# A change to a kernel

A Trainium2 kernel in raw Bass. Each change is traced through the code before it is run; then its result is given, and at the end why.

## The inputs

From the reference program:

~~~python
kernel_name = 'mk_xattn_ffn_d1_seqx_r2_a49de9'
~~~

The reference program's inputs, by name, type and shape:

~~~text
x: float32 [2, 2048, 512]
ctx_768: float32 [2, 77, 384]
L0_xattn_Wq: float32 [512, 512]
L0_xattn_Wk: float32 [384, 512]
L0_xattn_Wv: float32 [384, 512]
L0_xattn_Wo: float32 [512, 512]
L0_xattn_bo: float32 [512]
L0_ffn_gate_w: float32 [8, 512]
L0_ffn_w1: float32 [8, 512, 2048]
L0_ffn_w2: float32 [8, 2048, 512]
~~~

## The kernel

This version passes the check below. Parts that the changes do not touch are left out, as marked.

~~~python
import concourse.bass as bass
from concourse import mybir
from concourse.alu_op_type import AluOpType as ALU
from contextlib import ExitStack
import math
F32 = mybir.dt.float32
F32R = mybir.dt.float32r
BF16 = mybir.dt.bfloat16
U32 = mybir.dt.uint32
ACT = mybir.ActivationFunctionType
AX = mybir.AxisListType
P = 128
B, S, D = 2, 2048, 512
H, HD = 8, 64
J, CK = 77, 384
E, F = 8, 2048
CAP = 2 * S // E
KD, KC, KF = D // P, CK // P, F // P
# ... lines 19 to 22 left out
CH = [(c * P, min(P, HJ - c * P)) for c in range(-(-HJ // P))]
NCH = len(CH)
WC = NCH * P
TPB = 2
NT = S // P
NBLK = B * NT // TPB
COLS = B * E
CT = CAP // P
EPS = 1e-5
CAND = 3
ROUNDS = 15
# ... lines 34 to 36 left out
def xattn_expert_choice(nc, x, ctx, wq, wk, wv, wo, bo, gate_w, w1, w2, out):
# ... lines 38 to 43 left out
    with top:
# ... lines 45 to 113 left out
        ps = top.enter_context(nc.psum_tensor("ps", [P, 8, 512], F32))
# ... lines 115 to 130 left out
        G, GF = 4, KF // 4
# ... lines 132 to 135 left out
        BH = put("BH", 66560, [P, B, NCH, 2 * OC], F32R)
        BL = put("BL", 87360, [P, B, NCH, 2 * OC], F32R)
# ... lines 138 to 166 left out
        folds = [(kind, b, c) for kind, n in (("A", KD), ("B", NCH)) for b in range(B) for c in range(n)]
# ... lines 168 to 181 left out
        d_xn2 = [sem(f"d_xn2{i}") for i in range(2)]
        (v_st1, v_mv1, g_ve1, g_rs1, g_nb1, a_xn, p_xT, a_xTh, v_xTl, p_s, v_nmax, a_exp, v_rec, g_prob,
         p_tails, p_pT, a_tails, v_tails, a_pTh, v_pTl, p_o, v_x1, v_lg, g_nm2, a_sq2, g_var2, g_ve2, g_rs2, g_nb2, a_xn2, g_ring,
         g_sd, v_gmax, v_gsub, a_gexp, v_grec, v_gate) = (sem(n) for n in (
             "v_st1 v_mv1 g_ve1 g_rs1 g_nb1 a_xn p_xT a_xTh v_xTl p_s v_nmax a_exp v_rec g_prob "
             "p_tails p_pT a_tails v_tails a_pTh v_pTl p_o v_x1 v_lg g_nm2 a_sq2 g_var2 g_ve2 g_rs2 g_nb2 a_xn2 g_ring "
# ... lines 188 to 325 left out
        def act_fold(act, n):
            act.wait_ge(p_fold, n + 1)
            src, hi, _ = fold_bufs(n)
            nc.scalar.activation(hi, src, ACT.Copy).then_inc(e_hi, 1)
        def dve_fold(dve, n):
            dve.wait_ge(e_hi, n + 1)
            src, hi, lo = fold_bufs(n)
            nc.vector.tensor_tensor(lo, src, hi.bitcast(F32), ALU.subtract).then_inc(e_lo, 1)
        def act_setup(act):
# ... lines 335 to 337 left out
            for b in range(B):
                nc.scalar.activation(gate_cols(AH, b), gate_w_cols(), ACT.Copy).then_inc(e_gw, 1)
            for t in range(0, KD, 2):
                act.wait_ge(p_wqT, t + 1)
                nc.scalar.activation(wqT[:, t, :], ps[:, WQ_BANKS[t], :], ACT.Copy).then_inc(e_wqT[0], 1)
            for n in range(NA):
                act_fold(act, n)
                if n in (1, 3):
                    act.wait_ge(p_woT, n // 2 + 1)
                    nc.scalar.activation(woT[:, n - 1, :], ps[:, 6, :], ACT.Copy).then_inc(e_woT, 1)
        def dve_setup(dve):
# ... lines 349 to 357 left out
            nc.vector.tensor_scalar(gw_sb[:], gw_sb[:], gw_mean[:], None, ALU.subtract).then_inc(e_gcen, 1)
# ... lines 359 to 375 left out
            for m, (dst, step, bank) in enumerate(((kx, 0, 2), (vx, PAIR, 2))):
# ... lines 377 to 390 left out
                if m == 0:
                    dve_xTl(dve, 0)
                    dve.wait_ge(e_gw, B)
                    for b in range(B):
                        nc.vector.tensor_tensor(gate_cols(AL, b), gate_w_cols(), gate_cols(AH, b).bitcast(F32),
                                                ALU.subtract).then_inc(e_gwl, 1)
# ... lines 397 to 410 left out
        block_pTh = put("pTh", 108160, [P, TPB, NCH, P], F32R)
        block_pTl = put("pTl", 113280, [P, TPB, NCH, P], F32R)
        last_pTh = put("last_pTh", 151552, [P, TPB, NCH, P], F32R)
        last_pTl = put("last_pTl", 156672, [P, TPB, NCH, P], F32R)
# ... lines 415 to 421 left out
        LOOP = (4, NBLK // B)
        def steps(eng, body):
            for i in range(FIRST, LOOP[0]):
                body(i, i % 2, i // 2, lambda n: 0 <= n < NBLK)
            with eng.Fori(LOOP[0] // 2, LOOP[1] // 2, 1) as k:
                for u in range(2):
                    body(2 * k + u, u, k, lambda n: True)
            for i in range(LOOP[1], LAST + 1):
                body(i, i % 2, i // 2, lambda n: 0 <= n < NBLK)
        def transposed(i, has):
# ... lines 432 to 437 stand in the diff
            return ps[:, 2 * t:2 * t + 2, HALF:SC]
        def out_halves(t):
            return ps[:, 4 + 2 * t:6 + 2 * t, 0:D // 2]
        def gate_out_at(t):
            return ps[:, 4 + 2 * t:6 + 2 * t, D // 2:OC]
        def x_banks(n):
            return ps[:, 6:8, :] if isinstance(n, int) and n == 0 else ps[:, 0:2, :]
        (s_init, s_bits, s_cand, s_hit, s_cnt, s_tot, s_kept, s_thr, s_link, s_mask, s_before, s_placed,
         s_vals, h_hot, h_used, h_found, h_fsum, h_idx) = (sem(n) for n in (
             "s_init s_bits s_cand s_hit s_cnt s_tot s_kept s_thr s_link s_mask s_before s_placed "
             "s_vals h_hot h_used h_found h_fsum h_idx").split())
        SLOTS = 3
        GATED = NBLK // B + 1
        CHOICE = GATED + ROUNDS // SLOTS
        def at(i, n):
            return isinstance(i, int) and i == n
        def probs_at(i):
            return (last_pTh, last_pTl) if at(i, NBLK) else (block_pTh, block_pTl)
# ... lines 456 to 533 left out
        def dve_places(dve, b, m):
# ... lines 535 to 538 left out
            link(nc.vector.tensor_tensor(run2[:], run[:], sums.rearrange("p (c t) -> p c t", t=NT), ALU.subtract))
# ... lines 540 to 549 left out
        def dve_gate_parts(b):
            prob = probs[:, b]
            link(nc.vector.tensor_copy(gp[0][:], prob))
            link(nc.vector.tensor_tensor(rest1[:], prob, gp[0][:], ALU.subtract))
            link(nc.vector.tensor_copy(gp[1][:], rest1[:]))
            link(nc.vector.tensor_tensor(rest2[:], rest1[:], gp[1][:], ALU.subtract))
# ... lines 556 to 567 left out
        def dve_vals(b, e0, e1):
            n0, n1 = e0 * NT, e1 * NT
            shape = [P, n1 - n0, CT]
            def each(t):
                return t.unsqueeze(2).broadcast_to(shape)
            quarters = inq[:].rearrange("p c t q -> p (c t) q")[:, n0:n1, :]
            link(nc.vector.tensor_tensor(quarters, each(quarter[:].rearrange("p c t -> p (c t)")[:, n0:n1]),
                                         quarter_iota[:].unsqueeze(1).broadcast_to(shape), ALU.is_equal))
            numbers = [part_iota[:].broadcast_to([P, n1 - n0]), tile_iota[:, b].rearrange("p e t -> p (e t)")[:, n0:n1],
                       *(g[:].rearrange("p c t -> p (c t)")[:, n0:n1] for g in gp)]
            for v, number in enumerate(numbers):
                last = nc.vector.tensor_tensor(vals[:, b, e0:e1, :, v, :].rearrange("p c t q -> p (c t) q"),
                                               quarters, each(number), ALU.mult)
            last.then_inc(s_vals, 1)
# ... lines 582 to 598 left out
        def dve_found(dve, m, bank):
            c = LOOKUPS[m]
            dve.wait_ge(h_used, m + 1)
            nc.vector.tensor_copy(found[:].rearrange("p v q -> p (v q)"), choice(bank)[3]).then_inc(h_found, 1)
            dve.wait_ge(h_found, m + 1)
            nc.vector.tensor_tensor(fsum[:], found[:, 2, :], found[:, 3, :], ALU.add).then_inc(h_fsum, 1)
            nc.vector.scalar_tensor_tensor(out=flat_idx[:, bass.ds(c * CT, CT)], in0=found[:, 1, :], scalar=float(P),
                                           in1=found[:, 0, :], op0=ALU.mult, op1=ALU.add)
            dve.wait_ge(h_fsum, m + 1)
            nc.vector.tensor_tensor(flat_gate[:, bass.ds(c * CT, CT)], fsum[:], found[:, 4, :],
                                    ALU.add).then_inc(h_idx, 1)
        PLAIN = (0, 1, E, E + 1)
        NPE = len(PLAIN) // B
        LOOKUPS = PLAIN + tuple(b * E + e for e in range(NPE, E) for b in range(B))
        f_raw = [sem(f"f_raw{i}") for i in range(2)]
        (f_w1h, f_w2h, f_w1l, f_w2l, f_up, f_gelu, f_hh, f_h, f_down, f_out, f_tr, f_eTh, f_eTl, f_ya, f_yd, f_rows,
# ... lines 615 to 628 left out
        def sp_attention(sp):
            def step(i, u, has):
# ... lines 631 to 634 left out
                if has(i - 2):
# ... lines 636 to 639 left out
                    sp.dma_start(to2, XN2[:, u]).then_inc(d_xn2[u], 16)
# ... lines 641 to 674 left out
        def pool_mean2(pool, n):
# ... lines 676 to 679 left out
            pool.tensor_tensor(nm2[:], sum2[:], minus_over_d[:], ALU.mult).then_inc(g_nm2, 1)
        def pool_rstd2(pool, n):
# ... lines 682 to 690 left out
            pool.wait_ge(g_nm2, n + 1)
            pool.wait_ge(g_rs2, n + 1)
            pool.tensor_tensor(nb2[:], nm2[:], rs2[:], ALU.mult).then_inc(g_nb2, 1)
        def pool_gather(pool, i):
            c = PLAIN[i]
            pool.wait_ge(h_idx, i + 1)
            if i == 0:
                pool.wait_ge(a_xn, NBLK)
                for u in range(2):
                    pool.wait_ge(d_xn2[u], 16 * NBLK // B // 2)
# ... lines 701 to 707 left out
        def pool_attention(pool):
            def step(i, u, half, has):
                if at(i, NBLK):
# ... lines 711 to 726 left out
        def act_gate_exp(act, n):
            act.wait_ge(v_gsub, n + 1)
            act.wait_ge(g_rs2, n + 1)
            for t in range(TPB):
                last = nc.scalar.activation(gexp[:, t, :], gsub[:, t, :], ACT.Exp, scale=rs2[:, t:t + 1],
                                            accum_out=gsum[:, t:t + 1])
            last.then_inc(a_gexp, 1)
        def act_normalise(act, src, rs, nb, dst, ready, done, n, tiles=range(TPB)):
            act.wait_ge(ready, n + 1)
            for t in tiles:
                last = nc.scalar.activation(dst[:, t, :], src[:, t, :], ACT.Identity, bias=nb[:, t:t + 1],
                                            scale=rs[:, t:t + 1])
            if TPB - 1 in tiles:
                last.then_inc(done, 1)
        def act_squares(act, n, u):
            act.wait_ge(g_nm2, n + 1)
            for t in range(TPB):
                last = nc.scalar.activation(XN2[:, u, t, :], X1[:, u, t, :], ACT.Square, bias=nm2[:, t:t + 1],
                                            accum_out=ssq2[:, t:t + 1])
            last.then_inc(a_sq2, 1)
        def act_xTh(act, n):
            act.wait_ge(p_xT, n + 1)
            nc.scalar.activation(xTh[:], x_banks(n), ACT.Copy).then_inc(a_xTh, 1)
        def act_attention(act):
            def exp(i, t, u):
# ... lines 752 to 756 left out
                nc.scalar.activation(g1s[:, u, t, :].rearrange("p (h e) -> p h e", h=2), gate_scores_at(t), ACT.Copy,
                                     scale=ring[u][:, 2, t:t + 1])
                for h in range(H):
                    last = nc.scalar.activation(PR[:, t, h, :], tile_scores(t)[:, h // 4, h % 4, :], ACT.Exp,
                                                bias=nmax[:, t, h:h + 1], scale=-1.0,
                                                accum_out=ssum[:, t * H + h:t * H + h + 1])
                last.then_inc(a_exp, 1)
            def step(i, u, half, has):
                if has(i - 1):
                    pTh, _ = probs_at(i)
# ... lines 767 to 775 stand in the diff
                    act_squares(act, i - 2, u)
# ... lines 777 to 784 stand in the diff
                    act_gate_exp(act, i - 2)
                if has(i):
                    exp(i, 1, u)
                if has(i - 2):
                    act_normalise(act, X1[:, u], rs2, nb2, XN2[:, u], g_nb2, a_xn2, i - 2, (0,))
                if transposed(i, has):
                    act_xTh(act, i + 1)
                if has(i - 2):
                    act_normalise(act, X1[:, u], rs2, nb2, XN2[:, u], g_nb2, a_xn2, i - 2, (1,))
                if at(i, 0):
                    for n in range(NA, len(folds)):
                        act_fold(act, n)
# ... lines 797 to 805 stand in the diff
            last.then_inc(done, 1)
        def aggregate(st, mv, done):
            for t in range(TPB):
                last = nc.vector.bn_aggr(mv[:, t, :], st[:, t, :])
            last.then_inc(done, 1)
        def dve_gate_scores(dve, n):
            dve.wait_ge(v_lg, (n + 1) * TPB)
            nc.vector.tensor_reduce(gmax[:], glog[:], AX.X, ALU.max).then_inc(v_gmax, 1)
            dve.wait_ge(v_gmax, n + 1)
            nc.vector.tensor_tensor(gsub[:], glog[:], gmax[:].unsqueeze(2).broadcast_to([P, TPB, E]),
                                    ALU.subtract).then_inc(v_gsub, 1)
        def dve_gate(dve, n):
            dve.wait_ge(a_gexp, n + 1)
            nc.vector.reciprocal(grec[:], gsum[:]).then_inc(v_grec, 1)
            dve.wait_ge(v_grec, n + 1)
            b, pair = n // (NBLK // B), n % (NBLK // B) if isinstance(n, int) else n & (NBLK // B - 1)
            flat = probs[:].rearrange("p b e t -> p (b e t)")
            for t in range(TPB):
                to = b * (E * NT) + pair * TPB + t
                last = nc.vector.tensor_scalar(flat[:, bass.ds(to, E, step=NT)], gexp[:, t, :],
                                               grec[:, t:t + 1], None, ALU.mult)
            last.then_inc(v_gate, 1)
        def dve_x1(dve, n, t, u, loaded, stored):
            dve.wait_ge(p_o, n * TPB + t + 1)
            if t == 0:
                dve.wait_ge(d_xr[u], loaded)
                if stored is not None:
                    dve.wait_ge(d_x1[u], stored)
            nc.vector.scalar_tensor_tensor(out=X1[:, u, t].rearrange("p (h d) -> p h d", h=2), in0=out_halves(t),
                                           scalar=1.0, in1=XR[:, u, t].rearrange("p (h d) -> p h d", h=2),
                                           op0=ALU.mult, op1=ALU.add, accum_out=sum2[:, t:t + 1]).then_inc(v_x1, 1)
            if t == 0 and at(n, NBLK - 1):
                dve.wait_ge(v_gsub, n)
            nc.vector.tensor_tensor(glog[:, t].rearrange("p (h e) -> p h e", h=2), gate_out_at(t),
                                    g1s[:, u, t].rearrange("p (h e) -> p h e", h=2), ALU.add).then_inc(v_lg, 1)
        def dve_xTl(dve, n):
            dve.wait_ge(a_xTh, n + 1)
            nc.vector.tensor_tensor(xTl[:], x_banks(n), xTh[:].bitcast(F32), ALU.subtract).then_inc(v_xTl, 1)
        def dve_attention(dve):
            def reciprocal(i, t):
                dve.wait_ge(a_exp, 2 * i + t + 1)
                nc.vector.reciprocal(srec[:, t * H:(t + 1) * H],
                                     ssum[:, t * H:(t + 1) * H]).then_inc(v_rec, 1)
# ... lines 849 to 852 left out
            def step(i, u, half, has):
                if has(i - 2) and not at(i, NBLK):
                    dve_x1(dve, i - 2, 1, u, None, None)
                if at(i, NBLK):
                    dve_vals(0, 1, E // 2)
                pTh, pTl = probs_at(i)
                if has(i - 1):
                    dve.wait_ge(a_tails, i)
                    nc.vector.tensor_tensor(pTl[0:TAIL, :, NCH - 1, :], tails,
                                            pTh[0:TAIL, :, NCH - 1, :].bitcast(F32),
                                            ALU.subtract).then_inc(v_tails, 1)
                if round_at(i, 0) is not None:
                    dve_round(dve, 0, round_at(i, 0))
# ... lines 866 to 875 stand in the diff
                    dve_x1(dve, i - 2, 1, u, None, None)
                    for n in range(2):
                        dve_weights(dve, n)
                if has(i + 2):
                    dve.wait_ge(d_x[u], 16 * half + 32)
                    if has(i + 1):
                        dve.wait_ge(g_sd, i + 2)
                    nc.vector.bn_stats(st1[:, 0, :], XB[:, u, 0, :])
                if has(i):
                    maximum(i, 0)
                if at(i, 0):
# ... lines 887 to 894 left out
                if at(i, CHOICE + 1):
                    dve_vals(0, 0, 1)
                if has(i):
                    maximum(i, 1)
                if has(i + 2):
                    nc.vector.bn_stats(st1[:, 1, :], XB[:, u, 1, :]).then_inc(v_st1, 1)
                    dve.wait_ge(v_st1, i + 3)
                if has(i):
                    reciprocal(i, 0)
                if has(i + 2):
# ... lines 905 to 919 stand in the diff
                           16 * half - 16 + 16 * u if not isinstance(i, int) or i >= 3 else None)
                if transposed(i, has):
                    dve_xTl(dve, i + 1)
                if at(i, 0):
                    for n in range(NA, len(folds)):
                        dve_fold(dve, n)
                if at(i, GATED + 1):
                    dve_gate_parts(0)
                if at(i, CHOICE):
                    dve_chosen(dve, 0)
                if at(i, NBLK):
                    for k in range(KD):
                        dve_token_chunk(dve, 0, k, k)
                    dve_gate(dve, i - 2)
# ... lines 934 to 940 stand in the diff
                    last = nc.tensor.transpose(x_banks(n)[:, t, dk * P:(dk + 1) * P],
                                               XN[:, t, dk * P:(dk + 1) * P], ident[:])
            last.then_inc(p_xT, 1)
        def pe_gate_terms():
            for c in range(KD):
                for k in range(KD):
                    yield nc.tensor.matmul(ps[:, 6, c * E:(c + 1) * E], woT[:, c, k * P:(k + 1) * P], gwT[:, k, :],
                                           start=(k == 0), stop=(k == KD - 1))
        def pe_attention(pe):
            def three(psum, pairs):
                n = len(pairs)
                for k, (wh, wl, mh, ml) in enumerate(pairs):
# ... lines 953 to 956 left out
            def out_tile(i, t, between=None):
                n = i - 1
                if isinstance(n, int):
                    batch = n // (NBLK // B)
                    base = [(batch * NCH + c) * 2 * OC for c in range(NCH)]
                else:
                    base0 = pe.snap(n // (NBLK // B) * (NCH * 2 * OC))
                    base = [base0 + c * 2 * OC for c in range(NCH)]
                fh, fl = (m[:].rearrange("p b k n -> p (b k n)") for m in (BH, BL))
                pTh, pTl = probs_at(i)
                for h in range(2):
                    if h and between:
                        between()
                    last = three(ps[:, 4 + 2 * t + h, 0:OC],
                                 [(pTh[0:k, t, c, :], pTl[0:k, t, c, :],
                                   fh[0:k, bass.ds(base[c] + h * OC, OC)], fl[0:k, bass.ds(base[c] + h * OC, OC)])
                                  for c, (_, k) in enumerate(CH)])
                last.then_inc(p_o, 1)
# ... lines 975 to 989 left out
            def probs_T(i, has):
# ... lines 991 to 998 left out
                for t in range(TPB):
                    for c, (c0, n) in enumerate(CH[:-1]):
# ... lines 1001 to 1003 left out
            def step(i, u, half, has):
                if has(i):
                    pe.wait_ge(v_xTl, i + 1)
                if has(i - 1) and not at(i, NBLK):
                    if at(i, 1):
                        pe.wait_ge(e_lo, len(folds) - 1)
                    probs_T(i, has)
                if at(i, CHOICE + 1):
                    pe_before(pe, 0, 1)
                if at(i, 0):
                    pe.wait_ge(e_gwl, B)
                if has(i):
                    for t in range(TPB):
                        if at(i, 0):
                            pe.wait_ge(e_lo, NA - 1)
                        for part in range(2):
                            if has(i - 1) and (t, part) == (0, 1):
                                pe.wait_ge(v_tails, i)
                            if round_at(i, 0) is not None and (t, part) == (1, 0):
                                pe.wait_ge(v_lg, 2 * i - 2)
                                pe_round(pe, 0, round_at(i, 0))
                            if at(i, CHOICE + 1) and (t, part) == (1, 1):
                                pe.wait_ge(s_placed, 2)
                            scores(i, t, part)
                if round_at(i, 1) is not None:
                    pe_round(pe, 0, round_at(i, 1))
                if has(i - 1):
# ... lines 1031 to 1037 stand in the diff
                    pe_xT(i + 1)
                if at(i, 0):
                    pe.wait_ge(e_lo, NA)
                    pe.wait_ge(e_wog, 1)
                    pe.wait_ge(e_gdiag, 1)
                    pe.wait_ge(d_bo, 32)
                    for n in range(NA, len(folds)):
                        if n == NA + 2:
                            pe.wait_ge(a_exp, 2)
                        pe_fold(pe, n)
# ... lines 1048 to 1056 stand in the diff
                    def between():
                        if round_at(i, 2) is not None:
                            pe.wait_ge(a_exp, 2 * i + 2)
                            pe_round(pe, 0, round_at(i, 2))
                        if at(i, CHOICE):
                            pe.wait_ge(a_exp, 2 * i + 2)
# ... lines 1063 to 1068 stand in the diff
        S1, S2, S3 = 3, 5, 3
        w2h = put("w2h", 86016, [P, S2, D], F32R)
        w2l = put("w2l", 96256, [P, S2, D], F32R)
        w1h = put("w1h", 106496, [P, S1, KD, P], F32R)
        w1l = put("w1l", 112640, [P, S1, KD, P], F32R)
        first_w1h, first_w1l, first_w2h, first_w2l = (
            [put(f"{name}_{n}", 43008 + 4096 * m + 2048 * n, shape, F32R) for n in range(2)]
            for m, (name, shape) in enumerate((("first_w1h", [P, KD, P]), ("first_w1l", [P, KD, P]),
                                               ("first_w2h", [P, D]), ("first_w2l", [P, D]))))
        def w1_at(n):
            return (first_w1h[n][:], first_w1l[n][:]) if n < 2 else (w1h[:, n % S1], w1l[:, n % S1])
# ... lines 1080 to 1087 left out
        NS = E - NPE
        NG = NS * G
# ... lines 1090 to 1118 left out
        ND = B * CT
        F_ORDER = ((0, 2, 1, 3), (1, 3, 0, 2))
        T_SUMS = (TT2, TT3, TT1, TT4)
        T_BANKS = ((5, 6), (7, 1))
        T_AT = (54, 56, 58, 60)
        s_raw1 = [sem(f"s_raw1_{i}") for i in range(2)]
        s_raw2 = [sem(f"s_raw2_{i}") for i in range(2)]
        (s_prod, s_u1, s_c11, s_u2, s_u7, s_c22, s_c21, s_gelu, s_hid, s_sum, s_Wh, s_Wl, s_v2h, s_v2l, s_dn, s_ev, s_tr, s_Ta,
         s_T2, s_Td, s_Th, s_Tl, s_rows, s_scat) = (sem(f"s_{n}") for n in (
             "prod u1 c11 u2 u7 c22 c21 gelu hid sum Wh Wl v2h v2l dn ev tr Ta T2 Td Th Tl rows scat").split())
        def w_block(n, idx):
            k = {A11: 0, A12: 2, A22: 2, -1: 0}[idx]
# ... lines 1131 to 1139 stand in the diff
        TURNS_1 = tuple(range(KF // 2 + 3, KF - 1))
        HOTS = [q for q in range(VALS_AT + 1, 3 * KF + 4)
                if q % KF == KF - 1 or (q % KF > 1 and q % 2 == int(q < 2 * KF))]
        HOT_AT = {1: 4, **{m: HOTS[m - 2] for m in range(2, len(LOOKUPS))}}
        FOUND_AT = {1: 6, **{m: q + 1 for m, q in HOT_AT.items() if m > 1}}
        hot_of = {q: m for m, q in HOT_AT.items()}
        found_of = {q: m for m, q in FOUND_AT.items()}
        def turn(n):
            i, f = divmod(n, KF)
            turns = TURNS_1 if i == 1 else TURNS
            return turns.index(f) if i + 1 < len(PLAIN) and f in turns else None
        def sp_experts(sp):
            for gg in range(2, G * len(PLAIN)):
                sp_weights(sp, gg)
            for n in range(NG):
                e, g = NPE + n // G, n % G
                if n < 2:
                    sp.wait_ge(f_w2l, NPL - GF * (1 - n))
                else:
                    sp.wait_ge(s_Wl, NPR * (n - 2) + 3)
                    sp.wait_ge(s_sum, 4 * (n - 1))
                sp.dma_start(w1_raw[:, n % 2], group_w1(e, g)).then_inc(s_raw1[n % 2], 16)
# ... lines 1162 to 1167 stand in the diff
                if i:
                    pool.wait_ge(f_scat, i * CT * 16)
                for q in range(CT):
                    if q < CT // 2:
                        pool.wait_ge(f_yd, i * (CT // 2) + q + 1)
                    else:
                        pool.wait_ge(f_ya, i * (CT // 2) + q - CT // 2 + 1)
                    pool.indirect_dma_start(out=out_rows,
                                            out_offset=bass.IndirectOffsetOnAxis(ap=tok_idx[:, c, q:q + 1], axis=0),
                                            in_=Y[:, q, :], in_offset=None, compute_op=ALU.add,
# ... lines 1178 to 1189 left out
            def scatter_pair(x, j):
                c, q = j // CT * E + NPE + x, j % CT
                if j == 0 and x:
                    pool.wait_ge(s_scat, 16 * ND * x)
                elif j == 0:
                    pool.wait_ge(f_scat, 16 * CT * len(PLAIN))
                pool.wait_ge(s_ev, ND * (x * G + G - 1) + j + 1)
                pool.indirect_dma_start(out=out_rows,
                                        out_offset=bass.IndirectOffsetOnAxis(ap=tok_idx[:, c, q:q + 1], axis=0),
                                        in_=YS[:, j, :], in_offset=None, compute_op=ALU.add,
                                        ).then_inc(s_scat, 16)
            def t_low(x, j):
                for m, idx in enumerate(T_SUMS):
                    pool.wait_ge(s_Th, 4 * (2 * x + j) + m + 1)
                    pool.tensor_tensor(Tl[:, idx, j], Tf[:, idx, j], Th[:, idx, j].bitcast(F32),
                                       ALU.subtract).then_inc(s_Tl, 1)
            pool_mean2(pool, NBLK - 1)
            pool_rstd2(pool, NBLK - 1)
            for u in range(2):
                pool.wait_ge(d_xn2[u], 16 * NBLK // 2)
# ... lines 1210 to 1216 left out
            t_low(0, 0)
            t_low(0, 1)
            scatter(len(PLAIN) - 1)
            for n in range(NG):
                x, g = divmod(n, G)
                if g == 0 and x + 1 < NS:
                    gather_pair(x + 1, 0)
                    gather_pair(x + 1, 1)
                if g == G - 1:
                    for j in range(ND):
# ... lines 1227 to 1233 stand in the diff
                act.wait_ge(f_raw[gg % 2], 32 * (gg // 2 + 1))
            if n >= 2 + S1:
                act.wait_ge(f_up, n - S1 + 1)
            nc.scalar.activation(w1_at(n)[0], w1_raw[:, gg % 2, :, j * P:(j + 1) * P], ACT.Copy).then_inc(f_w1h, 1)
            if n >= 2 + S2:
                act.wait_ge(f_down, n - S2 + 1)
            nc.scalar.activation(w2_at(n)[0], w2_raw[:, gg % 2, j, :], ACT.Copy).then_inc(f_w2h, 1)
        def dve_weights(dve, n):
            gg, j = divmod(n, GF)
            dve.wait_ge(f_w1h, n + 1)
            nc.vector.tensor_tensor(w1_at(n)[1], w1_raw[:, gg % 2, :, j * P:(j + 1) * P],
                                    w1_at(n)[0].bitcast(F32), ALU.subtract).then_inc(f_w1l, 1)
            dve.wait_ge(f_w2h, n + 1)
            nc.vector.tensor_tensor(w2_at(n)[1], w2_raw[:, gg % 2, j, :], w2_at(n)[0].bitcast(F32),
                                    ALU.subtract).then_inc(f_w2l, 1)
        def act_token_chunk(act, i, k, bank):
            act.wait_ge(f_tr, i * KD + k + 1)
            nc.scalar.activation(eTh[i % 2][:, k, :], ps[:, bank, :], ACT.Copy).then_inc(f_eTh, 1)
        def dve_token_chunk(dve, i, k, bank):
            dve.wait_ge(f_eTh, i * KD + k + 1)
            nc.vector.tensor_tensor(eTl[i % 2][:, k, :], ps[:, bank, :], eTh[i % 2][:, k, :].bitcast(F32),
                                    ALU.subtract).then_inc(f_eTl, 1)
        def pe_token_chunk(pe, i, k, bank):
            if k == 0:
                pe.wait_ge(f_rows, 16 * CT * (i + 1))
            if bank == 6:
                pe.wait_ge(f_eTl, i * KD + k)
            for c in range(CT):
                last = nc.tensor.transpose(ps[:, bank, c * P:(c + 1) * P],
                                           rows_in[0][:, c, k * P:(k + 1) * P], ident[:])
            last.then_inc(f_tr, 1)
        def act_experts(act):
            def slot(n):
                if n + 2 < NPL:
                    act_weights(act, n + 2)
                act.wait_ge(f_up, n + 1)
# ... lines 1270 to 1277 stand in the diff
                    act_token_chunk(act, (n - 1) // KF + 1, k, 6)
                if n - 1 in T_AT:
                    t_stage(0, T_AT.index(n - 1), (6, 7))
                if n == T_AT[1] + 2:
                    t_high(0, 0)
                if n == T_AT[3] + 1:
                    for idx in W_ORDER[0:3]:
                        w_high(0, idx)
                if n == T_AT[3] + 2:
                    t_high(0, 1)
# ... lines 1288 to 1292 left out
            def t_stage(x, s, banks):
                j = s // 2
                act.wait_ge(s_tr, 4 * x + s + 1)
                if s % 2 == 0:
                    nc.scalar.activation(Th[:, B11, j], ps[:, banks[0], :], ACT.Copy)
                    nc.scalar.activation(Tf[:, TT3, j], ps[:, banks[1], :], ACT.Copy).then_inc(s_Ta, 1)
                else:
                    nc.scalar.activation(Th[:, B21, j], ps[:, banks[0], :], ACT.Copy)
                    nc.scalar.activation(Th[:, B22, j], ps[:, banks[1], :], ACT.Copy).then_inc(s_Ta, 1)
            def t_high(x, j):
                act.wait_ge(s_Td, 4 * x + 2 * j + 2)
                for idx in T_SUMS:
                    nc.scalar.activation(Th[:, idx, j], Tf[:, idx, j], ACT.Copy).then_inc(s_Th, 1)
            def w_high(n, idx):
# ... lines 1307 to 1315 left out
                nc.scalar.activation(Wh[:, idx], src, ACT.Copy).then_inc(s_Wh, 1)
            def w2_high(n, fs):
                if fs[0] == 0:
                    act.wait_ge(s_raw2[n % 2], 16 * (n // 2 + 1))
                    if n:
                        act.wait_ge(s_dn, ND * n)
                    else:
                        act.wait_ge(f_down, NPL)
                for f in fs:
                    nc.scalar.activation(v2h[:, f], w2_raw[:, n % 2, f, :], ACT.Copy).then_inc(s_v2h, 1)
# ... lines 1326 to 1342 left out
            def keep_u2(n, q):
                act.wait_ge(s_prod, NU * n + 5 + 2 * q)
                nc.scalar.activation(u2[:, q], ps[:, ALPHA[q], :], ACT.Copy).then_inc(s_u2, 1)
            def keep_u1(n, q):
                act.wait_ge(s_prod, NU * n + 1 + 2 * q)
                act.wait_ge(s_c11, 2 * n + q)
                nc.scalar.activation(u1[:], ps[:, ALPHA[q], :], ACT.Copy).then_inc(s_u1, 1)
            def keep_u7(n, q):
                act.wait_ge(s_prod, NU * n + 6 + 3 * q)
                act.wait_ge(s_c22, 2 * n + q)
                nc.scalar.activation(u7[:], ps[:, GAMMA[q], :], ACT.Copy).then_inc(s_u7, 1)
            def group(n):
# ... lines 1355 to 1369 left out
                last = g == G - 1 and x + 1 < NS
# ... lines 1371 to 1383 left out
            for n in range(NPL):
                slot(n)
                if n % KF == KF - 1:
                    i = n // KF
                    if i:
                        act.wait_ge(f_scat, 16 * CT * i)
                    for c in range(CT // 2, CT):
# ... lines 1391 to 1394 left out
                        nc.scalar.activation(Y[:, c, :], ps[:, c, :], ACT.Copy,
# ... lines 1396 to 1398 left out
        def dve_experts(dve):
            def slot(n):
# ... lines 1401 to 1405 left out
                nc.vector.tensor_copy(hh[:, n % S3], hf[:, n % 2, :]).then_inc(f_hh, 1)
                dve.wait_ge(f_hh, n + 1)
                nc.vector.tensor_tensor(hl[:, n % S3], hf[:, n % 2, :], hh[:, n % S3].bitcast(F32),
                                        ALU.subtract).then_inc(f_h, 1)
                k = turn(n - 1)
                if k is not None:
                    dve_token_chunk(dve, (n - 1) // KF + 1, k, 6)
                if n - 1 in T_AT:
                    t_stage(0, T_AT.index(n - 1), (6, 7))
                if n in found_of:
# ... lines 1416 to 1422 stand in the diff
                if n == CHOICE_AT:
                    dve_masks(dve, 1)
                if n == CHOICE_AT + 1:
                    dve_chosen(dve, 1)
                if n == CHOICE_AT + 2:
                    dve_places(dve, 1, 1)
                    dve_rows(dve, 1)
                if n == CHOICE_AT + 3:
                    dve_gate_parts(1)
                if n == VALS_AT:
                    dve_vals(1, 0, E)
# ... lines 1434 to 1442 left out
            def t_stage(x, s, banks):
# ... lines 1444 to 1446 left out
                if s % 2 == 0:
                    nc.vector.tensor_tensor(Tl[:, B11, j], x0, Th[:, B11, j].bitcast(F32), ALU.subtract)
                    nc.vector.tensor_tensor(Tf[:, TT1, j], Tf[:, TT3, j], x0, ALU.subtract).then_inc(s_Td, 1)
                else:
                    dve.wait_ge(s_Td, 4 * x + s)
                    nc.vector.tensor_tensor(Tf[:, TT2, j], x1, Tf[:, TT1, j], ALU.subtract).then_inc(s_T2, 1)
                    nc.vector.tensor_tensor(Tl[:, B21, j], x0, Th[:, B21, j].bitcast(F32), ALU.subtract)
                    nc.vector.tensor_tensor(Tl[:, B22, j], x1, Th[:, B22, j].bitcast(F32), ALU.subtract)
                    nc.vector.tensor_tensor(Tf[:, TT3, j], x1, Tf[:, TT3, j], ALU.subtract)
                    dve.wait_ge(s_T2, 2 * x + j + 1)
                    nc.vector.tensor_tensor(Tf[:, TT4, j], x0, Tf[:, TT2, j], ALU.subtract).then_inc(s_Td, 1)
            def w_sum(n, idx):
# ... lines 1459 to 1464 left out
                elif idx == SS2:
                    dve.wait_ge(s_sum, 4 * n + 1)
                    one, two, op = Wf[:, SS1], a11, ALU.subtract
                elif idx == SS4:
                    dve.wait_ge(s_sum, 4 * n + 2)
                    one, two, op = a12, Wf[:, SS2], ALU.subtract
                else:
                    one, two, op = a11, a21, ALU.subtract
                nc.vector.tensor_tensor(Wf[:, idx], one, two, op).then_inc(s_sum, 1)
            def w_low(n, idx):
# ... lines 1475 to 1480 left out
                nc.vector.tensor_tensor(Wl[:, idx], src, Wh[:, idx].bitcast(F32), ALU.subtract).then_inc(s_Wl, 1)
            def w2_low(n, fs):
                for f in fs:
                    dve.wait_ge(s_v2h, GF * n + f + 1)
                    nc.vector.tensor_tensor(v2l[:, f], w2_raw[:, n % 2, f, :], v2h[:, f].bitcast(F32),
                                            ALU.subtract).then_inc(s_v2l, 1)
# ... lines 1487 to 1499 left out
            def low(n, m):
                b, f = HIDDEN[m]
                dve.wait_ge(s_gelu, ND * n + m + 1)
                nc.vector.tensor_tensor(hlS[:, b, f], hfS[:, b, f], hhS[:, b, f].bitcast(F32),
                                        ALU.subtract).then_inc(s_hid, 1)
            def evict(n, j):
# ... lines 1506 to 1508 left out
                dve.wait_ge(s_dn, ND * n + j + 1)
                if g == 0:
                    if j == 0 and x:
                        dve.wait_ge(s_scat, 16 * ND * x)
# ... lines 1513 to 1515 left out
                else:
                    if j == 0:
                        dve.wait_ge(s_ev, ND * n)
                    nc.vector.scalar_tensor_tensor(out=YS[:, j], in0=src, scalar=gate, in1=YS[:, j],
                                                   op0=ALU.mult, op1=ALU.add).then_inc(s_ev, 1)
            def group(n):
                x, g = divmod(n, G)
                more, last = n + 1 < NG, g == G - 1 and x + 1 < NS
# ... lines 1524 to 1565 left out
                for j in range(5, ND):
                    evict(n, j)
            for n in range(NPL):
                slot(n)
                if n % KF == KF - 1:
                    i = n // KF
                    if i:
                        dve.wait_ge(f_scat, 16 * CT * i)
                    for c in range(CT // 2):
                        dve.wait_ge(f_out, i * (CT - 1) + c + 1)
                        nc.vector.tensor_scalar(Y[:, c, :], ps[:, c, :], tok_gate[:, PLAIN[i], c:c + 1],
                                                None, ALU.mult).then_inc(f_yd, 1)
            for n in range(NG):
                group(n)
        def pe_experts(pe):
# ... lines 1581 to 1593 stand in the diff
                    nc.tensor.matmul(ps[:, 4 + n % 2, :], wh, tl, start=False, stop=False)
                    last = nc.tensor.matmul(ps[:, 4 + n % 2, :], wl, th, start=False, stop=(k == KD - 1))
                last.then_inc(f_up, 1)
            def down(n):
                f = n % KF
                pe.wait_ge(f_h, n + 1)
                pe.wait_ge(f_w2l, n + 1)
                for c in range(CT):
                    th, tl = (t[:, n % S3, c * P:(c + 1) * P] for t in (hh, hl))
                    wh, wl = w2_at(n)
                    nc.tensor.matmul(ps[:, c, :], th, wh, start=(f == 0), stop=False)
                    nc.tensor.matmul(ps[:, c, :], th, wl, start=False, stop=False)
                    last = nc.tensor.matmul(ps[:, c, :], tl, wh, start=False, stop=(f == KF - 1))
                    if f == KF - 1 and c < CT - 1:
                        last.then_inc(f_out, 1)
                last.then_inc(f_down, 1)
            def slot(n):
                up(n)
                if n in COUNTS_AT:
                    pe_round(pe, 1, COUNTS_AT.index(n))
# ... lines 1614 to 1620 left out
                if n % KF >= 2:
                    down(n - 2)
                if turn(n) is not None:
                    pe_token_chunk(pe, n // KF + 1, turn(n), 6)
                if n in T_AT:
                    t_stage(0, T_AT.index(n), (6, 7))
                if n % KF == KF - 1:
                    down(n - 1)
                    down(n)
            def t_stage(x, s, banks):
                k = s // 2 + 2 * (s % 2)
                if s == 0:
                    pe.wait_ge(s_rows, 16 * ND * (x + 1))
                if x == 0:
                    if s == 0:
                        pe.wait_ge(h_idx, len(LOOKUPS))
                        pe.wait_ge(f_eTl, KD * len(PLAIN))
                    else:
                        pe.wait_ge(s_Td, s)
                elif s == 1:
                    pe.wait_ge(s_gelu, ND * G * x)
# ... lines 1642 to 1648 left out
            def product(n, m):
# ... lines 1650 to 1661 left out
                if idx == A11:
                    if n:
                        pe.wait_ge(s_gelu, ND * (n - 1) + 6 + 2 * q)
                    elif q == 0:
                        pe.wait_ge(f_gelu, NPL)
                if idx == A12 and q == 1:
                    if n:
                        pe.wait_ge(s_ev, ND * (n - 1) + 6)
# ... lines 1670 to 1689 left out
            def down_chunk(n, j, t):
# ... lines 1691 to 1693 left out
                if t == 0:
                    if j < 2 and n:
                        pe.wait_ge(s_ev, ND * (n - 1) + 7 + j)
                    elif j < 2:
                        pe.wait_ge(f_ya, CT // 2 * len(PLAIN) - 1 + j)
                    elif j >= 3:
                        pe.wait_ge(s_ev, ND * n + j - 2)
                if c == 0:
                    pe.wait_ge(s_hid, ND * n + HIDDEN.index((b, f)) + 1)
# ... lines 1703 to 1711 left out
            def group(n):
# ... lines 1713 to 1720 left out
                for j in range(2, ND):
                    if g == G - 1 and x + 1 < NS and 2 <= j < 6:
# ... lines 1723 to 1772 left out
~~~

## The check

Each version is built for the chip and then run in the instruction-level simulator with its race detector on. The run must end, and the outputs must be finite and agree with the reference within bounds. A version can fail by a data race, a semaphore race, a deadlock, NaN or inf, wrong values, a read of memory that it has not written, or a refusal by the build. The simulator fills memory that was never written with NaN and refuses most reads of bytes that still belong to an earlier tile. The race detector takes semaphore waits and drains, with what follows from them, as order. Queue order serves between TensorE's matmuls and transposes, except in the row-tile case below; on another engine it does not order a compute instruction's write after an earlier compute instruction's read, whatever the distance. It also counts as data races, when nothing orders them, two engines on one PSUM bank and 32-partition quadrant, reads included; two matmuls from different row tiles of one tiling mode into one bank and quadrant; and two Pool instructions in which different Q7 cores both read or both write the same 16 partitions, the cores being counted from each operand's start partition. A wait on an engine's compute instruction covers its earlier compute instructions. Most reads of SBUF or PSUM bytes last written under another tensor's name are refused, padding included.

## Change 1, to the kernel above

~~~diff
--- before.py
+++ after.py
@@ -432,6 +432,10 @@
             return has(i + 1) and not at(i, -1)
         def tile_scores(t):
             return ps[:, 2 * t:2 * t + 2, 0:HALF].rearrange("p s (h j) -> p s h j", j=J)
+        def transposed_parts(i):
+            return (slice(0, 1), slice(1, 2)) if at(i, NBLK) else (slice(0, TPB),)
+        def transposed_at(tiles):
+            return ps[:, 4 + tiles.start:4 + tiles.stop, :].rearrange("p t (c q) -> p t c q", q=P)
         TAIL = CH[-1][1]
         tails = ps[0:TAIL, 1:3, SC:SC + P]
         def gate_scores_at(t):
@@ -767,9 +771,12 @@
                     act.wait_ge(p_tails, i)
                     nc.scalar.activation(pTh[0:TAIL, :, NCH - 1, :], tails, ACT.Copy).then_inc(a_tails, 1)
                     act.wait_ge(p_pT, i)
-                    nc.scalar.activation(pTh[:, :, 0:NCH - 1, :],
-                                         ps[:, 4:6, :].rearrange("p t (c q) -> p t c q", q=P),
-                                         ACT.Copy).then_inc(a_pTh, 1)
+                    for tiles in transposed_parts(i):
+                        nc.scalar.activation(pTh[:, tiles, 0:NCH - 1, :], transposed_at(tiles),
+                                             ACT.Copy).then_inc(a_pTh, 1)
+                if at(i, NBLK):
+                    for n in range(2):
+                        act_weights(act, n)
                 if has(i - 2):
                     if not isinstance(i, int) or i >= 4:
                         act.wait_ge(d_xn2[u], 16 * half - 16)
@@ -777,8 +784,6 @@
                 if has(i):
                     exp(i, 0, u)
                 if at(i, NBLK):
-                    for n in range(2):
-                        act_weights(act, n)
                     for k in range(KD):
                         act_token_chunk(act, 0, k, k)
                 if has(i - 2):
@@ -797,9 +802,6 @@
                 if has(i + 2):
                     act_normalise(act, XB[:, u], rs1, nb1, XN, g_nb1, a_xn, i + 2)
             steps(act, step)
-            act.wait_ge(d_xn2[(NBLK - 1) % 2], 16 * (NBLK // 2 - 1))
-            act_squares(act, NBLK - 1, (NBLK - 1) % 2)
-            act_gate_exp(act, NBLK - 1)
         def stats(src, st, done):
             for t in range(TPB):
                 last = nc.vector.bn_stats(st[:, t, :], src[:, t, :])
@@ -866,10 +868,11 @@
                 if at(i, CHOICE + 1):
                     dve_places(dve, 0, 1)
                 if has(i - 1):
-                    dve.wait_ge(a_pTh, i)
-                    nc.vector.tensor_tensor(pTl[:, :, 0:NCH - 1, :],
-                                            ps[:, 4:6, :].rearrange("p t (c q) -> p t c q", q=P),
-                                            pTh[:, :, 0:NCH - 1, :].bitcast(F32), ALU.subtract).then_inc(v_pTl, 1)
+                    for m, tiles in enumerate(transposed_parts(i)):
+                        dve.wait_ge(a_pTh, i + m)
+                        nc.vector.tensor_tensor(pTl[:, tiles, 0:NCH - 1, :], transposed_at(tiles),
+                                                pTh[:, tiles, 0:NCH - 1, :].bitcast(F32),
+                                                ALU.subtract).then_inc(v_pTl, 1)
                 if at(i, CHOICE + 1):
                     dve_rows(dve, 0)
                 if at(i, NBLK):
@@ -905,15 +908,16 @@
                     aggregate(st1, mv1, v_mv1)
                 if at(i, CHOICE + 1):
                     dve_one_hot(0)
+                if at(i, CHOICE + 1):
+                    reciprocal(i, 1)
+                    dve_found(dve, 0, 0)
                 if has(i - 2) and not at(i, NBLK):
                     dve_gate(dve, i - 2)
-                if at(i, CHOICE + 1):
-                    dve_found(dve, 0, 0)
                 if round_at(i, 2) is not None:
                     dve_round(dve, 0, round_at(i, 2))
                 if at(i, CHOICE):
                     dve_masks(dve, 0)
-                if has(i):
+                if has(i) and not at(i, CHOICE + 1):
                     reciprocal(i, 1)
                 if has(i - 1):
                     dve_x1(dve, i - 1, 0, 1 - u, 16 * half + 16 * u,
@@ -934,7 +938,6 @@
             steps(dve, step)
             dve_x1(dve, NBLK - 1, 1, (NBLK - 1) % 2, None, None)
             dve_gate_scores(dve, NBLK - 1)
-            dve_vals(0, E // 2, E)
         def pe_xT(n):
             for t in range(TPB):
                 for dk in range(KD):
@@ -1031,7 +1034,10 @@
                     if at(i, 1):
                         pe.wait_ge(e_lo, len(folds))
                     pe.wait_ge(v_pTl, i)
-                    out_tile(i, 0)
+                    def second_tile():
+                        if at(i, NBLK):
+                            pe.wait_ge(v_pTl, i + 1)
+                    out_tile(i, 0, second_tile)
                 if transposed(i, has):
                     pe.wait_ge(a_xn, i + 2)
                     pe.wait_ge(a_exp, 2 * i + 1)
@@ -1048,9 +1054,6 @@
                 if at(i, CHOICE + 1):
                     pe.wait_ge(a_exp, 2 * i + 1)
                     pe_lookup(pe, 0, 0)
-                if at(i, NBLK):
-                    for k in range(KD):
-                        pe_token_chunk(pe, 0, k, k)
                 if has(i - 1):
                     if has(i - 2):
                         pe.wait_ge(v_lg, 2 * i - 2)
@@ -1063,6 +1066,9 @@
                             pe_before(pe, 0, 0)
                         if at(i, NBLK - 1):
                             probs_T(i + 1, has)
+                        if at(i, NBLK):
+                            for k in range(KD):
+                                pe_token_chunk(pe, 0, k, k)
                     out_tile(i, 1, between)
             steps(pe, step)
         NPL = len(PLAIN) * KF
@@ -1131,9 +1137,9 @@
             half = {A11: 0, A12: 0, A22: 1, -1: 1}[idx]
             raw = w1_raw[:, n % 2].rearrange("p k (q two f) -> p k q two f", two=2, f=P)
             return raw[:, k:k + 2, :, half, :]
-        ROUNDS_AT = tuple(range(2, KF + 1))
+        ROUNDS_AT = tuple(range(3, KF + 2))
         assert len(ROUNDS_AT) == ROUNDS
-        COUNTS_AT = tuple(q + 2 if q == KF else q + 1 for q in ROUNDS_AT)
+        COUNTS_AT = tuple(q + 1 for q in ROUNDS_AT)
         CHOICE_AT = COUNTS_AT[-1]
         VALS_AT = CHOICE_AT + 4
         TURNS = tuple(range(KF // 2, KF, 2))
@@ -1162,6 +1168,7 @@
                 if n >= 2:
                     sp.wait_ge(s_v2l, GF * (n - 1))
                 sp.dma_start(w2_raw[:, n % 2], group_w2(e, g)).then_inc(s_raw2[n % 2], 16)
+            sp.wait_ge(s_scat, 16 * ND * NS)
         def pool_experts(pool):
             def scatter(i):
                 c = PLAIN[i]
@@ -1227,7 +1234,6 @@
                         scatter_pair(x, j)
                         if x + 1 < NS and j in (3, 5):
                             t_low(x + 1, j // 2 - 1)
-            pool.wait_ge(s_scat, 16 * ND * NS)
         def act_weights(act, n):
             gg, j = divmod(n, GF)
             if j == 0:
@@ -1270,8 +1276,12 @@
                 if n >= 2:
                     act.wait_ge(f_h, n - 1)
                 nc.scalar.activation(hf[:, n % 2, :], ps[:, 4 + n % 2, :], ACT.Gelu).then_inc(f_gelu, 1)
+                u = (NBLK - 1) % 2
                 if n == 0:
-                    u = (NBLK - 1) % 2
+                    act.wait_ge(d_xn2[u], 16 * (NBLK // 2 - 1))
+                    act_squares(act, NBLK - 1, u)
+                if n == 2:
+                    act_gate_exp(act, NBLK - 1)
                     act_normalise(act, X1[:, u], rs2, nb2, XN2[:, u], g_nb2, a_xn2, NBLK - 1)
                 k = turn(n - 1)
                 if k is not None:
@@ -1416,7 +1426,9 @@
                     dve_found(dve, found_of[n], BANK[1])
                 if n in hot_of:
                     dve_one_hot(hot_of[n])
-                if n == 1:
+                if n == 2:
+                    dve_vals(0, E // 2, E)
+                if n == 3:
                     dve_gate(dve, NBLK - 1)
                 if n in ROUNDS_AT:
                     dve_round(dve, 1, ROUNDS_AT.index(n))
@@ -1581,13 +1593,13 @@
             def up(n):
                 i, f = divmod(n, KF)
                 pe.wait_ge(f_w1l, n + 1)
-                if f == 0:
-                    pe.wait_ge(f_eTl, (i + 1) * KD)
                 if n < 2:
                     pe.wait_ge(v_lg, NBLK * TPB - 1)
                 if n >= 2:
                     pe.wait_ge(f_gelu, n - 1)
                 for k in range(KD):
+                    if f == 0:
+                        pe.wait_ge(f_eTl, i * KD + k + 1)
                     th, tl = eTh[i % 2][:, k, :], eTl[i % 2][:, k, :]
                     wh, wl = (w[:, k, :] for w in w1_at(n))
                     nc.tensor.matmul(ps[:, 4 + n % 2, :], wh, th, start=(k == 0), stop=False)
~~~

### Trace

1. Hunks in order.
- New helpers: `transposed_parts` gives two one-tile slices at step NBLK, else one slice; `transposed_at` views banks 4 and 5.
- ACT: pTh is copied in parts (`a_pTh`). `act_weights(0..1)` moves ahead of `act_squares`. The tail squares and gate exp for block 15 leave attention.
- DVE: pTl is made in parts (`v_pTl`). At CHOICE+1, `reciprocal(i, 1)` and `dve_found` go before `dve_gate`. `dve_vals(0, E // 2, E)` leaves the tail.
- PE: `out_tile(i, 0)` gets a callback. Token transposes (banks 0..3) move inside `out_tile(16, 1)`.
- Rounds of batch 1 shift by one slot. The final `s_scat` wait goes from Pool to SP.
- ACT slots 0 and 2 take block 15's squares, gate exp and normalise. DVE slot 2 takes the vals, slot 3 the gate. `up` waits `f_eTl` per chunk.

Constants: NBLK 16, KF 16, KD 4, CT 4, NPL 64, GATED 9, CHOICE 14, NCH 5.

2. Do the split counts hold? Steps 1..15 raise `a_pTh` once each, to 15; step 16 raises it to 16, then 17. DVE waits `i + m`, which is 16 then 17, and raises `v_pTl` to 16 then 17. PE waits 16, runs half 0 of tile 0, then waits 17 through `if h and between`. Middle trips get `slice(0, 2)`, because `at` is false for a symbolic i, so the old single counts stand.

3. Do PE writes meet reads of banks 4 and 5? Tile 0's transposes sit in bank 4 and tile 1's in bank 5. Half 0 of `out_tile(16, 0)` writes `4 + 2 * t + h` = bank 4 after `v_pTl` 16, when ACT and DVE have both read bank 4. Half 1 writes bank 5 only after 17. During this DVE reads bank 4 while ACT reads bank 5, which are different banks. The tail rows of pTl come from an earlier DVE instruction, so `v_pTl` 16 covers them. Tile 1 of pTl is read by `out_tile(16, 1)`, which is after the wait for 17.

4. Is `act_weights` too early? It writes first_w1h and first_w2h, within 43008..59392. The space below BH at 66560 appears to hold AH and AL, though their `put` lines are left out; PE reads those in `scores`. ACT has just waited `p_pT` 16. That increment comes from `probs_T(i + 1, has)` issued in step 15's `between`, after the scores of block 15. A wait on an engine's compute instruction covers its earlier compute instructions, so those reads are finished. The `f_raw` wait was already ahead of block 14's normalise, so the only wait newly behind it is `g_nm2` 15. DVE reaches `dve_x1(14, 1)` needing only `a_pTh` 17, which ACT raised before. No cycle forms.

5. Can the moved token chunks hang? Before half 1 of `out_tile(16, 1)`, PE waits `f_rows` 64. The gather needs `h_idx` 1, `a_xn` 16 and eight stored blocks, none dependent on `p_o` 32. ACT waits `f_tr`, and DVE waits `f_eTh` only after `dve_x1(15, 0)`, which needs `p_o` 31 from tile 0. The `v_lg` 30 wait ahead of tile 1 is fed by `dve_x1(14, 1)`, earlier on DVE. Banks 0..3 had their last readers before `v_pTl` 16 (tails, scores, found), through `a_pTh` for ACT. The chain is acyclic.

6. Step 15 on DVE: `reciprocal(15, 1)` waits `a_exp` 32. ACT reaches exp tile 1 after `act_gate_exp(13)`, which needs `v_gsub` 14. The old `dve_gate(13)` at this same place needed `a_gexp` 14, hence `v_gsub` 14, so that is produced above. `v_rec` keeps two increments in the same order. `dve_found` reads bank 0, and ACT's exp of tile 1, complete at `a_exp` 32, uses banks 2 and 3. The lookup followed `a_exp` 31, so tile 0 was already read. `h_idx` merely arrives before gate 13 instead of after it.

7. `up(0)` writes bank 4 after `v_lg` 31. That is block 15, tile 0, whose reads of banks 4 and 5 are the last ones. Each chunk k waits `i * KD + k + 1` and reads only chunk k. By k = 3 the full count of 4 is met, so `down(0)` on banks 0..3 follows all the token reads. Bank 6 under `turn` comes after `f_h` waits in earlier `down` calls, which lie past `dve_x1(15, 1)`.

8. Block 15's ACT work: slot 0 runs squares after gelu 0; Pool's `pool_rstd2(15)` then makes `g_rs2` 16; slot 2 waits `v_gsub` 16 and `g_rs2` 16. Does exp overwrite gexp while `dve_gate(14)` reads it? `v_gsub` 16 is raised after `dve_gate(14)` on DVE, so that wait closes it. DVE slot 3 waits `a_gexp` 16 from ACT slot 2, whose gelu 2 is already out. PE's first count is in slot 4. XN2 block 15 is stored after slot 2, and Pool's full `d_xn2` wait needs nothing later than that.

9. Rounds: slots 3..17, counts 4..18, so CHOICE_AT stays 18. Round 14 at DVE slot 17 feeds PE slot 18, whose `up(18)` needs only `f_gelu` 17. Each count is one PE slot after its round, as before.

Formerly gate 15 was in slot 1 and round 0 in slot 2, with slot 2's `dve.wait_ge(f_hh, n + 1)` between them. Now both sit in slot 3, after that wait, with gate immediately before round 0. Does round 0 wait for the probs? The Trainium skill's VectorE page says its DRAIN does not make a same-engine read after a write safe. `dve_gate` raises `v_gate`, but the body of `dve_round` is left out, so whether it waits there is not shown. A semaphore raised on exactly this write suggests a wait, yet this is the place least closed.

10. `dve_vals(0, 4, 8)` in slot 2: it writes inq and vals for experts 4..7 from gp and quarter. Batch 1 overwrites those sources at slots 20 and 21, after many `f_hh` waits. Lookup 1 is expert 1, in the earlier vals range; lookups of experts 4..7 come after VALS_AT 22. The `s_vals` order is unchanged: 1, 2, 3, then batch 1.

11. SP's last wait is `16 * ND * NS` = 768, the full total of the scatters, issued after all its loads. No load depends on that wait, and the output is complete at the end.

12. Weighing: counts, banks and waits close on the printed lines. The riskiest new access is bank 5's overwrite by half 1 of tile 0, closed by `pe.wait_ge(v_pTl, i + 1)`. The remaining doubt is round 0 reading probs right after gate 15, which would be a data race if no hidden wait covers gate 15's write. The forecast is a pass.

Verdict before the run: it passes the check (chance of passing: 77 in 100).

### Result

The version failed with a data race.

~~~text
RaceCondition: Single-core race (core 0)
WRITE(sum2_85) without proper synchronization with prior op READ(sum2_85) which is Pool instruction #231, but this WRITE is only synchronized with Pool instructions through #225.
Prior Instruction I-962 :  PL TensorTensor wait:S[g_nb2]>=14 out=[dt.float32@nm2_87_set:[[2, 128], [1, 2]]] in=[dt.float32@sum2_85_set:[[2, 128], [1, 2]], dt.float32@minus_over_d_84_set:[[2, 128], [1, 2]]] op=AluOpType.mult  update:S[g_nm2]++1
Current Instruction I-5245 : DVE TensorScalarPtr wait:S[d_x11]>=112 out=[dt.float32@X1_142_set+1024:[[2048, 128], [1, 512]], dt.float32@sum2_85_set:[[2, 128], [1, 1]]] in=[dt.float32@ps_set+2048:[[4096, 128], [512, 2], [1, 256]], 1, dt.float32@XR_137_set+1024:[[2048, 128], [1, 512]]] op0=AluOpType.mult reverse0=False op1=AluOpType.add reverse1=False apply_transpose=False is_tensor_scalar_addr=False is_scalar_tensor_tensor=True is_tensor_tensor_scan=False negate_second_output=False  update:S[v_x1]++1
~~~

## Trying a fix

The message names a DVE write of `sum2` without order after Pool's read in `pool_mean2(14)`, which raises `g_nm2` to 15; DVE's view of Pool stops at #225, the read is #231. The write, waiting `d_x1` 112, is `dve_x1(15, 0)` at step 16. In middle steps `dve_gate(i - 2)` supplies the order, through `a_gexp` and `g_rs2`, but at step 16 it comes after the write. There `dve_weights` waits `f_w1h`, and ACT formerly raised that after `act_squares(14)` had waited `g_nm2` 15. The change moved `act_weights` ahead of the squares, cutting this link. A repair can put `g_nm2` 15 before the `accum_out` write. A direct wait in `dve_x1` keeps the moved lines; `dve_x1(15, 1)` then follows it too.

~~~diff
--- before.py
+++ after.py
@@ -832,4 +832,6 @@
             if t == 0:
                 dve.wait_ge(d_xr[u], loaded)
+                if at(n, NBLK - 1):
+                    dve.wait_ge(g_nm2, n)
                 if stored is not None:
                     dve.wait_ge(d_x1[u], stored)
~~~

`g_nm2` 15 is raised by the very read that the message names, so the write follows it. The mean needs `dve_x1(14, 1)`, which DVE issues earlier in step 16, and the gather likely ahead or behind needs nothing from block 15's x1, so no cycle should form; the old order imposed the same dependence. The chief risk is a second race hidden by this one, in left-out Pool lines or the shifted rounds. Chance of passing: 85 in 100.

The patched version passed the check.

The run confirms that waiting for `g_nm2` 15 before the write removes the reported race, and no second one showed; the patched version was not run on a chip. The patch cures the fault and gives up only an overlap that was never safe, DVE's tile 0 sum of block 15 beside Pool's mean of block 14. The same wait could stand in DVE's step 16, just ahead of `dve_x1(i - 1, 0)`. The forecast's place for the gather is a guess at left-out lines.

## Why change 1 failed

The deciding rule is in the Trainium skill's architecture page: engines run in parallel unless a semaphore stands between them. Before the change the order was real but indirect: ACT's wait for the mean stood ahead of its weight copies, and DVE waited for those copies before it summed the next block. A chip could therefore take block 15's sum into block 14's mean; whether it does depends on timing (not run).

The trace in hindsight. Step 4 failed. It saw the exact move and wrote "the only wait newly behind it is `g_nm2` 15", then asked only about first_w1h, first_w2h and a cycle. The word "only" was false too: ACT's `act.wait_ge(d_xn2[u], 16 * half - 16)`, `d_xn2[0]` 112 at step 16, also fell behind `act_weights`, though the check reported nothing on it. It never asked which DVE writes had relied on the `g_nm2` wait through `f_w1h`. Following DVE's step 16 in printed order, with the outputs of each call listed, would have shown it.

Step 4's "needing only `a_pTh` 17" leaves out `p_o` 30, for which `dve_x1(14, 1)` itself waits; PE gave it in step 15, so the no-cycle finding stands. Step 12's "counts, banks and waits close on the printed lines" was false. Its leftover doubt, round 0 after gate 15, was not what the check reported; the patched version leaves that code as it is and passed.

Step 9's "as before" is false for the last round: the old `COUNTS_AT` put the count of slot 16's round in slot 18, two slots later. Its `up(18)` also waits `f_w1l` 19, so it does not need "only `f_gelu` 17". Neither slip hid a fault, since the patched version keeps those lines and passed.

To carry over. When a block that raises a semaphore is moved ahead of a wait on its engine, list every consumer of that semaphore and check whether a later read or write there relied on the wait indirectly. Here that was a one-buffer statistic, `sum2`, at the one step where the usual order of gate and sum is reversed.
